# Feed-forward output product computed with tokens on partitions, with a broadcast row of scales replacing the turn back, plus the weight preparation that supplies the row

A Trainium2 kernel in raw Bass, reviewed for correctness before it was run.

## The reference

~~~python
import numpy as np
import jax
import jax.numpy as jnp
def _softmax(x, axis=-1):
    return jax.nn.softmax(x, axis=axis)
def _gelu(x):
    return jax.nn.gelu(x, approximate=True)
def _silu(x):
    return jax.nn.silu(x)
def _sigmoid(x):
    return jax.nn.sigmoid(x)
def _layernorm(x, axis=-1, eps=1e-05):
    m = jnp.mean(x, axis=axis, keepdims=True)
    v = jnp.var(x, axis=axis, keepdims=True)
    return (x - m) / jnp.sqrt(v + eps)
def _scatter_add(tgt, idx, src, axis=0):
    return tgt.at[idx].add(src)
def _segment_sum(src, seg, n):
    return jax.ops.segment_sum(src, seg, n)
kernel_name = 'mk_seq_preln_d1_jaxref_r4_96f8ed'
def setup_inputs(seed: int=0):
    np.random.seed(seed)
    _w = jnp.asarray
    def _L0_attn_setup():
        import jax, jax.numpy as jnp
        import numpy as np
        B, T, D = (2, 512, 256)
        H = 16
        HD = D // H
        WINDOW = 128
        N_GLOBAL = 1
        SCALE = 1.0 / np.sqrt(HD)
        def _attend_mask(T):
            idx = jnp.arange(T)
            dist = jnp.abs(idx[:, None] - idx[None, :])
            attend = dist <= WINDOW
            glb = idx < N_GLOBAL
            attend = attend | glb[:, None] | glb[None, :]
            return attend
        key = jax.random.key(seed)
        ks = jax.random.split(key, 5)
        scale_w = 1.0 / np.sqrt(D)
        return {'x': jax.random.normal(ks[0], (B, T, D), dtype=jnp.float32), 'Wq': jax.random.normal(ks[1], (D, D), dtype=jnp.float32) * scale_w, 'Wk': jax.random.normal(ks[2], (D, D), dtype=jnp.float32) * scale_w, 'Wv': jax.random.normal(ks[3], (D, D), dtype=jnp.float32) * scale_w, 'Wo': jax.random.normal(ks[4], (D, D), dtype=jnp.float32) * scale_w}
    _L0_attn_in = _L0_attn_setup()
    def _L0_ffn_setup():
        import jax, jax.numpy as jnp
        import numpy as np
        def _bitlinear(x, w_latent):
            scale = jax.lax.stop_gradient(jnp.clip(jnp.mean(jnp.abs(w_latent), axis=1, keepdims=True), 1e-05, None))
            tern = jnp.clip(jnp.round(w_latent / scale), -1.0, 1.0)
            w = w_latent + jax.lax.stop_gradient(tern - w_latent)
            return x @ (w * scale).T
        key = jax.random.key(seed)
        ks = jax.random.split(key, 6)
        dim, hidden, rank = (256, 1024, 16)
        B, S = (4, 1024)
        x = jax.random.normal(ks[0], (B, S, dim), dtype=jnp.float32)
        w_fc = 0.02 * jax.random.normal(ks[1], (hidden, dim), dtype=jnp.float32)
        w_proj = 0.02 * jax.random.normal(ks[2], (dim, hidden), dtype=jnp.float32)
        u = 0.02 * jax.random.normal(ks[3], (hidden, rank), dtype=jnp.float32)
        v = 0.02 * jax.random.normal(ks[4], (rank, dim), dtype=jnp.float32)
        fast_b = jax.random.normal(ks[5], (rank, rank), dtype=jnp.float32)
        gate = jnp.float32(0.05)
        return {'x': x, 'fast_b': fast_b, 'w_fc': w_fc, 'w_proj': w_proj, 'u': u, 'v': v, 'gate': gate}
    _L0_ffn_in = _L0_ffn_setup()
    _d = {'L0_attn_x': _L0_attn_in['x'], 'L0_attn_Wq': _L0_attn_in['Wq'], 'L0_attn_Wk': _L0_attn_in['Wk'], 'L0_attn_Wv': _L0_attn_in['Wv'], 'L0_attn_Wo': _L0_attn_in['Wo'], 'L0_ffn_fast_b': _L0_ffn_in['fast_b'], 'L0_ffn_w_fc': _L0_ffn_in['w_fc'], 'L0_ffn_w_proj': _L0_ffn_in['w_proj'], 'L0_ffn_u': _L0_ffn_in['u'], 'L0_ffn_v': _L0_ffn_in['v'], 'L0_ffn_gate': _L0_ffn_in['gate']}
    _x0 = _d['L0_attn_x']
    _d['L0_attn_x'] = jax.random.normal(jax.random.fold_in(jax.random.key(seed), 1), (4, 2048, 256), dtype=_x0.dtype)
    del _x0
    return _d
def reference(L0_attn_x, L0_attn_Wq, L0_attn_Wk, L0_attn_Wv, L0_attn_Wo, L0_ffn_fast_b, L0_ffn_w_fc, L0_ffn_w_proj, L0_ffn_u, L0_ffn_v, L0_ffn_gate):
    def _L0_attn_ref(x, Wq, Wk, Wv, Wo):
        import jax, jax.numpy as jnp
        import numpy as np
        B, T, D = (2, 512, 256)
        H = 16
        HD = D // H
        WINDOW = 128
        N_GLOBAL = 1
        SCALE = 1.0 / np.sqrt(HD)
        def _attend_mask(T):
            idx = jnp.arange(T)
            dist = jnp.abs(idx[:, None] - idx[None, :])
            attend = dist <= WINDOW
            glb = idx < N_GLOBAL
            attend = attend | glb[:, None] | glb[None, :]
            return attend
        Bb, Tt, Dd = x.shape
        q = (x @ Wq.T).reshape(Bb, Tt, H, HD).transpose(0, 2, 1, 3)
        k = (x @ Wk.T).reshape(Bb, Tt, H, HD).transpose(0, 2, 1, 3)
        v = (x @ Wv.T).reshape(Bb, Tt, H, HD).transpose(0, 2, 1, 3)
        attend = _attend_mask(Tt)
        logits = jnp.einsum('bhqd,bhkd->bhqk', q, k) * SCALE
        logits = jnp.where(attend[None, None, :, :], logits, -jnp.inf)
        weights = jax.nn.softmax(logits, axis=-1)
        weights = jnp.nan_to_num(weights)
        out = jnp.einsum('bhqk,bhkd->bhqd', weights, v)
        out = out.transpose(0, 2, 1, 3).reshape(Bb, Tt, Dd)
        return out @ Wo.T
    def _L0_ffn_ref(x, fast_b, w_fc, w_proj, u, v, gate):
        import jax, jax.numpy as jnp
        import numpy as np
        def _bitlinear(x, w_latent):
            scale = jax.lax.stop_gradient(jnp.clip(jnp.mean(jnp.abs(w_latent), axis=1, keepdims=True), 1e-05, None))
            tern = jnp.clip(jnp.round(w_latent / scale), -1.0, 1.0)
            w = w_latent + jax.lax.stop_gradient(tern - w_latent)
            return x @ (w * scale).T
        h = _bitlinear(x, w_fc) + gate * (x @ v.T @ fast_b.T @ u.T)
        r = jnp.maximum(h, 0.0)
        return _bitlinear(r * r, w_proj)
    x = L0_attn_x
    x = x + _L0_attn_ref(_layernorm(x, axis=-1), L0_attn_Wq, L0_attn_Wk, L0_attn_Wv, L0_attn_Wo)
    x = x + _L0_ffn_ref(_layernorm(x, axis=-1), L0_ffn_fast_b, L0_ffn_w_fc, L0_ffn_w_proj, L0_ffn_u, L0_ffn_v, L0_ffn_gate)
    return x
_drawn_inputs = setup_inputs
def setup_inputs(seed=0):
    import zlib
    import numpy as np
    out = dict(_drawn_inputs(seed))
    spreads = {}
    factors = {'L0_ffn_fast_b': 8.0, 'L0_ffn_u': 8.0, 'L0_ffn_v': 8.0}
    for name, (base, spread) in spreads.items():
        noise = np.random.default_rng([zlib.crc32(name.encode()), seed]).standard_normal(out[name].shape)
        drawn = base * np.exp(spread * noise) if base else spread * noise
        out[name] = jnp.asarray(drawn.astype(out[name].dtype))
    for name, factor in factors.items():
        out[name] = (out[name] * factor).astype(out[name].dtype)
    return out
~~~

## The kernel before

This version passed the check below.

Parts that the change does not touch are left out, as marked.

~~~python
from contextlib import ExitStack
import numpy as np
import concourse.bass as bass
from concourse import mybir
ACT = mybir.ActivationFunctionType
ALU = mybir.AluOpType
AX = mybir.AxisListType
F32 = mybir.dt.float32
F32R = mybir.dt.float32r
BF16 = mybir.dt.bfloat16
P = 128
B, T, D = 4, 2048, 256
H, HD = 16, 16
HID = 1024
RANK = 16
MH = HID // P
N = B * T
KT = D // P
GT = 512
TB = GT // P
G = N // GT
GB = T // GT
VW = HD + 1
VROW = H * VW
EPS = 1e-5
QSCALE = 1.0 / float(np.sqrt(HD))
NEG = -3.0e38
ROUND = 4
DMA = 16
HIGH, MID, LOW = 0, 1, 2
PLACE = ({LOW: 0, MID: 1, HIGH: 2}, {HIGH: 0, MID: 1, LOW: 2})
SLOTS = 6
SINGLES = ((MID, HIGH, HIGH), (HIGH, MID, HIGH))
SLOT_ROWS = SLOTS * HD
SHIFT_ROWS = 3
NQ = 4
UPG = H // NQ
UNITS = G * UPG
UPB = GB * UPG
P0_BUFS = 2 * UPG
WIN = GT + 2 * P
# ... lines 42 to 79 left out
class Norm:
    STEPS = 9
    def __init__(self, nc, ctx, name):
        def sb(n, shape):
            return ctx.enter_context(nc.sbuf_tensor(f"{name}_{n}", shape, F32))
# ... lines 85 to 92 left out
        self.s_step = ctx.enter_context(nc.semaphore(f"{name}_step"))
        self.s_sd = ctx.enter_context(nc.semaphore(f"{name}_sd"))
        self.s_back = ctx.enter_context(nc.semaphore(f"{name}_back"))
# ... lines 96 to 137 left out
def stage_project(nc, x, weights, qk_dram, kf_dram, va_dram):
    with ExitStack() as ctx:
        def sb(name, shape, dt=F32):
            return ctx.enter_context(nc.sbuf_tensor(f"p_{name}", shape, dt))
        def sem(name):
            return ctx.enter_context(nc.semaphore(f"p_{name}"))
# ... lines 144 to 155 left out
        banks = [ctx.enter_context(nc.psum_tensor(f"p_bank{i}", [P, GT], F32)) for i in range(8)]
# ... lines 157 to 166 left out
        STORES = 2 * KT + 2
        x_v = x.rearrange("b (g t p) d -> (b g) p t d", t=TB, p=P)
        LN, LT, LP = 1, 2, 3
# ... lines 170 to 250 left out
        def _(act):
            for w in range(3):
                act.wait_ge(s_wt, w + 1)
                act.activation(wt_hi[:, w].rearrange("p k n -> p (k n)"), banks[w][:], ACT.Copy).then_inc(s_whi, 1)
            def mid(q, u):
                act.wait_ge(s_rest, q.g * 4 + u + 1)
                act.activation(parts[:, q.par, u, PLACE[u // KT][MID], :], rest[:, u, :], ACT.Copy).then_inc(s_mid, 1)
            def body(at):
                q = at(LP)
                if q:
                    wait(act, s_out[q.par], q.half * DMA * STORES)
                for u in range(2 * KT):
                    if q:
# ... lines 264 to 266 left out
                        act.activation(parts[:, q.par, u, PLACE[u // KT][HIGH], :], qk_bank[u][:], ACT.Copy,
                                       scale=QSCALE if u < KT else 1.0).then_inc(s_high, 1)
                    if u == KT and (t := at(LT)):
                        wait(act, s_v, (t.g - 2) * 2 + 2)
                        for k in range(KT):
                            act.wait_ge(s_t, t.g * KT + k + 1)
                            act.activation(xt_hi[:, t.par, k, :], t_bank[k][:], ACT.Copy).then_inc(s_hi, 1)
                    if q and u:
                        mid(q, u - 1)
# ... lines 276 to 290 left out
        def _(dve):
# ... lines 292 to 297 left out
            def body(at):
                q = at(LP)
                for u in range(2 * KT):
                    if q:
                        dve.wait_ge(s_high, q.g * 4 + u + 1)
                        wait(dve, s_low, (q.g - 1) * 4 + u + 1)
                        dve.scalar_tensor_tensor(out=rest[:, u, :], in0=qk_bank[u][:],
                                                 scalar=QSCALE if u < KT else 1.0,
                                                 in1=parts[:, q.par, u, PLACE[u // KT][HIGH], :],
                                                 op0=ALU.mult, op1=ALU.subtract).then_inc(s_rest, 1)
                    if u == KT and (t := at(LT)):
                        for k in range(KT):
                            dve.wait_ge(s_hi, t.g * KT + k + 1)
                            dve.tensor_tensor(xt_lo[:, t.par, k, :], t_bank[k][:],
                                              xt_hi[:, t.par, k, :].bitcast(F32), ALU.subtract).then_inc(s_lo, 1)
                    if u == 1 and (t := at(LN)):
                        dve.wait_ge(s_x[t.ring], (t.turn + 1) * DMA)
                        norm.front(dve, xb[:, t.ring], t)
                if q := at(LN):
# ... lines 317 to 347 left out
SCORE_TILES = ((0, 0, 1, 0, 3), (0, 3, -1, 0, 1),
               (1, 0, 0, 0, 2), (1, 2, 3, 2, 2),
               (2, 0, 4, 3, 1), (2, 1, 2, 1, 3))
HEAD_COLS = 3 * GT
CUT_LOW = ((0, 1), (6, 1), (8, 2))
CUT_HIGH = ((2, 2), (5, 1), (11, 1))
SUM_ORDER = (1, 2, 0, 3, -1, 4)
CHUNK = 2 * GT
CHUNKS = NQ * HEAD_COLS // CHUNK
TILES = NQ * TB
TURN_OF_M, TURN_OF_S, TURN_BANKS = 3, TILES + 1, 3
TURN_OF_TILE = tuple(j if j < TURN_OF_M else j + 1 for j in range(TILES))
TILE_OF_TURN = {k: j for j, k in enumerate(TURN_OF_TILE)}
TURNS = TILES + 2
assert TURNS % TURN_BANKS == 0
L_KEY0, L_MAX, L_SHIFT, L_SCORE, L_SUM, L_OUT, L_STORE = 2, 3, 4, 6, 7, 8, 9
AFTER_TILE = (
# ... lines 365 to 370 left out
def stage_attend(nc, qk_dram, va_dram, o_dram):
    with ExitStack() as ctx:
        def sb(name, shape, dt=F32):
            return ctx.enter_context(nc.sbuf_tensor(f"a_{name}", shape, dt))
        def sem(name):
            return ctx.enter_context(nc.semaphore(f"a_{name}"))
# ... lines 377 to 400 left out
        score = [ctx.enter_context(nc.psum_tensor(f"a_score{i}", [P, CHUNK], F32)) for i in range(2)]
        sum_bank = ctx.enter_context(nc.psum_tensor("a_sum", [P, GT], F32))
        turn = [ctx.enter_context(nc.psum_tensor(f"a_turn{i}", [P, GT], F32)) for i in range(TURN_BANKS)]
# ... lines 404 to 418 left out
        LOADS = 2 * (1 + len(SINGLES[0]))
# ... lines 420 to 465 left out
        def _(pool):
# ... lines 467 to 478 left out
            for g in range(2):
                for q in range(UPG):
                    pool.memset(kw[g][q][SLOT_ROWS:rows, :, :], 1.0).then_inc(s_ones, 1)
                    pool.wait_ge(s_ones, g * UPG + q + 1)
            exp_turn = Turn(pool, s_exp, "exp_turn", CHUNKS // 2, CHUNKS // 2)
# ... lines 484 to 493 left out
            def body(at):
                if u := at(L_SCORE):
                    pool.wait_ge(s_p0, u.n + 1)
                    if u.gi == 0:
                        pool.tensor_tensor(p0[:, u.p0], p0[:, u.p0], gate0[:], ALU.mult).then_inc(s_gate, 1)
                        pool.wait_ge(s_gate, u.batch * UPG + u.hq + 1)
                        pool.wait_ge(s_v0[u.hq], (u.batch + 1) * DMA)
                    wait(pool, s_num, u.n - 3)
                    values = v0[:, u.hq * NQ * VW:(u.hq + 1) * NQ * VW].rearrange("p (h e) -> p h e", h=NQ)
                    pool.tensor_tensor(
                        t0[:, u.hq], values[:, :, 0:HD].unsqueeze(1).broadcast_to([P, TB, NQ, HD]),
                        p0[:, u.p0].rearrange("p h t -> p t h").unsqueeze(3).broadcast_to([P, TB, NQ, HD]),
                        ALU.mult).then_inc(s_t0, 1)
                if u := at(L_SHIFT):
                    pool.wait_ge(s_m_read, u.n + 1)
# ... lines 509 to 521 left out
                if u := at(L_STORE):
# ... lines 523 to 527 left out
                    pool.tensor_tensor(o, num[:, u.upar], rden[:, u.upar].unsqueeze(3).broadcast_to([P, TB, NQ, HD]),
                                       ALU.mult).then_inc(s_o, 1)
            march(pool, body, L_STORE)
        @block.tensor
        def _(pe):
            pe.wait_ge(s_init, 4)
            pe.wait_ge(s_pool, 2)
            def body(at):
# ... lines 536 to 567 left out
                def max_tile(j):
# ... lines 569 to 584 left out
                    pe.matmul(turn[k % TURN_BANKS][:, hi:hi + 1], lhs, k0[0:SLOT_ROWS, key:key + 1],
                              start=True, stop=True).then_inc(s_tile, 1)
                def score_bank(n):
                    if not us:
# ... lines 589 to 640 left out
        def _(act):
            def body(at):
                if u := at(L_STORE):
# ... lines 644 to 646 left out
                    act.activation(turned[:, u.upar],
                                   turn[TURN_OF_S % TURN_BANKS][:].rearrange("p (t h e) -> p t h e", t=TB, h=NQ)
                                   [:, :, :, 0:VW], ACT.Copy).then_inc(s_s_read, 1)
                if u := at(L_OUT):
                    act.wait_ge(s_sum, u.n + 1)
                    wait(act, s_s, u.n - 1)
                    act.activation(sums[:, u.upar, :], sum_bank[:], ACT.Copy).then_inc(s_sumout, 1)
                us, ud = at(L_SCORE), at(L_SHIFT)
                for c in range(CHUNKS):
# ... lines 656 to 666 left out
                    if ud and c == 3:
                        act.wait_ge(s_shift, ud.n * 3 + 1)
                        act.activation(shift[:, ud.upar, MID, :], rest[:], ACT.Copy).then_inc(s_shift, 1)
                    if ud and c == 1:
                        t_in = turn[TURN_OF_M % TURN_BANKS][0:TILES, 0:P]
# ... lines 672 to 674 left out
                        act.activation(shift[:, ud.upar, HIGH, :], t_in, ACT.Copy, scale=-1.0)
                        act.activation(neg[:], t_in, ACT.Copy, scale=-1.0).then_inc(s_m_read, 1)
            march(act, body, L_STORE)
        @block.vector
        def _(dve):
# ... lines 680 to 686 left out
            def body(at):
# ... lines 688 to 707 left out
                if uo:
                    wait(dve, s_o, uo.n - 1)
                    dve.wait_ge(s_s_read, uo.n + 1)
                    dve.tensor_tensor(den[:, uo.upar], turned[:, uo.upar, :, :, HD],
                                      p0[:, uo.p0].rearrange("p h t -> p t h"), ALU.add).then_inc(s_den, 1)
                if ux:
                    dve.wait_ge(s_tile_read, ux.n * TILES + TILES)
# ... lines 715 to 731 left out
class Weights:
    def __init__(self, nc, ctx):
        def sb(name, shape, dt=F32):
            return ctx.enter_context(nc.sbuf_tensor(f"w_{name}", shape, dt))
        self.ident = sb("ident", [P, P])
        self.wo_hi, self.wo_lo = sb("wo_hi", [P, KT, D], F32R), sb("wo_lo", [P, KT, D], F32R)
        self.w1_hi, self.w1_lo = sb("w1_hi", [P, KT, HID], F32R), sb("w1_lo", [P, KT, HID], F32R)
        self.w2_t = sb("w2_t", [P, MH, D], F32R)
        self.mag2 = sb("mag2", [P, KT])
def stage_row_zero(nc, qk_dram, kf_dram, va_dram, o_dram, wo, fast_b, w_fc, w_proj, u, v, gate, weights):
    CH = T // GT
    NB = T // P
    QR = 32
    RUN = 32
    with ExitStack() as ctx:
        def sb(name, shape, dt=F32):
            return ctx.enter_context(nc.sbuf_tensor(f"z_{name}", shape, dt))
        def sem(name):
            return ctx.enter_context(nc.semaphore(f"z_{name}"))
# ... lines 751 to 757 left out
        EARLY = B - 1
# ... lines 759 to 770 left out
        wo_in = sb("wo_in", [P, KT, D])
        w1_in = sb("w1_in", [P, MH, D])
        w1_low = sb("w1_low", [P, MH, D])
        w2_in = sb("w2_in", [P, KT, HID])
        w2_tern = sb("w2_tern", [P, KT, HID])
        mag1, half1, nhalf1 = sb("mag1", [P, MH]), sb("half1", [P, MH]), sb("nhalf1", [P, MH])
        half2, nhalf2 = sb("half2", [P, KT]), sb("nhalf2", [P, KT])
        u_in, u_t = sb("u_in", [P, MH, RANK]), sb("u_t", [P, P])
        u_m = sb("u_m", [P, MH, P])
        tile_of = sb("tile_of", [P, MH])
        fb_t = sb("fb_t", [RANK, RANK])
        fb_rep = sb("fb_rep", [RANK, MH, RANK])
        v_in = sb("v_in", [RANK, D])
        gate_c = sb("gate", [P, 1])
        low_v = sb("low_v", [P, D])
        ident, wo_hi, wo_lo, w1_hi, w1_lo, w2_t, mag2 = (
            weights.ident, weights.wo_hi, weights.wo_lo, weights.w1_hi, weights.w1_lo, weights.w2_t, weights.mag2)
        psum = ctx.enter_context(nc.psum_tensor("z_psum", [P, 8, GT], F32))
        banks = [psum[:, i, :] for i in range(8)]
        scores, turned, sums, total = psum[:, 0:4, :].rearrange("p a n -> p (a n)"), psum[:, 4:6, :], banks[6], banks[7]
        s_q, s_k, s_v, s_pool = sem("q"), sem("k"), [sem("v_first"), sem("v_last")], sem("pool")
        s_qd, s_sc, s_max, s_exp = sem("qd"), sem("sc"), sem("max"), sem("exp")
        s_turn, s_wt, s_sum, s_pick, s_tot, s_row, s_out = (
            sem("turn"), sem("wt"), sem("sum"), sem("pick"), sem("tot"), sem("row"), sem("out"))
        s_in, s_w1in, s_w2in, s_wpool = sem("weights_in"), sem("w1_in"), sem("w2_in"), sem("weights_pool")
        s_prep, s_wolo, s_pt, s_pc = sem("prep"), sem("wo_lo"), sem("prep_turned"), sem("prep_copied")
        s_m1, s_low, s_w1, s_w1hi = sem("low_v"), sem("low"), sem("w1"), sem("w1_hi")
        s_scale, s_tern = sem("scale"), sem("ternary")
        WEIGHTS = 5
        block = ctx.enter_context(nc.Block())
        @block.sync
        def _(sp):
            for dst, src, sem_in in (
                    (w1_in[:], w_fc.rearrange("(m p) k -> p m k", p=P), s_w1in),
# ... lines 805 to 828 left out
        def _(pool):
            identity(pool, ident[:], s_wpool)
            block_mask(pool, tile_of[:], MH, RANK, 0, [s_wpool, 2])
            pool.wait_ge(s_wpool, 5)
            count = [s_pool, 0]
            for k in range(KT):
# ... lines 835 to 842 left out
        POOL_DONE = 3 * (KT + 1) + 5
        @block.vector
        def _(dve):
            def ternary(w, tern, mag, half, nhalf, width, n, steps, terns):
                dve.tensor_reduce(mag[:], w[:], AX.X, ALU.add, apply_absolute_value=True).then_inc(s_scale, 1)
                dve.wait_ge(s_scale, steps + 1)
                dve.tensor_scalar(mag[:], mag[:], 1.0 / width, 1e-5, ALU.mult, ALU.max).then_inc(s_scale, 1)
                dve.wait_ge(s_scale, steps + 2)
                dve.tensor_scalar(half[:], mag[:], 0.5, None, ALU.mult)
                dve.tensor_scalar(nhalf[:], mag[:], -0.5, None, ALU.mult).then_inc(s_scale, 1)
                dve.wait_ge(s_scale, steps + 3)
                for m in range(n):
                    dve.tensor_scalar(tern[:, m, :], w[:, m, :], nhalf[:, m:m + 1], None, ALU.is_lt).then_inc(s_tern, 1)
                dve.wait_ge(s_tern, terns + n)
                for m in range(n):
                    ins = dve.scalar_tensor_tensor(out=tern[:, m, :], in0=w[:, m, :], scalar=half[:, m:m + 1],
                                                   in1=tern[:, m, :], op0=ALU.is_gt, op1=ALU.subtract)
                    ins.then_inc(s_tern, 1)
                dve.wait_ge(s_tern, terns + 2 * n)
            dve.wait_ge(s_w1in, DMA)
            ternary(w1_in, w1_low, mag1, half1, nhalf1, D, MH, 0, 0)
            dve.wait_ge(s_in, WEIGHTS * DMA)
            dve.tensor_copy(fb_rep[:], fb_t[:].unsqueeze(1).broadcast_to([RANK, MH, RANK])).then_inc(s_prep, 1)
            dve.wait_ge(s_m1, 1)
            dve.tensor_scalar(low_v[:], banks[2][:, 0:D], gate_c[:, 0:1], None, ALU.mult).then_inc(s_m1, 1)
            dve.wait_ge(s_pc, 1)
            dve.tensor_tensor(wo_lo[:].rearrange("p k n -> p (k n)"), banks[0][:],
                              wo_hi[:].bitcast(F32).rearrange("p k n -> p (k n)"), ALU.subtract).then_inc(s_wolo, 1)
            for m in range(MH):
                if m % 2 == 0:
                    dve.wait_ge(s_low, m // 2 + 1)
                dve.scalar_tensor_tensor(out=w1_low[:, m, :], in0=w1_low[:, m, :], scalar=mag1[:, m:m + 1],
                                         in1=banks[4 + m // 2][:, m % 2 * D:(m % 2 + 1) * D],
                                         op0=ALU.mult, op1=ALU.add).then_inc(s_w1, 1)
            dve.wait_ge(s_w2in, DMA)
            ternary(w2_in, w2_tern, mag2, half2, nhalf2, HID, KT, 3, 2 * MH)
            for n in range(4):
                k, c = n // 2, n % 2 * GT
                dve.wait_ge(s_w1hi, n + 1)
                dve.tensor_tensor(w1_lo[:, k, c:c + GT], banks[n][:], w1_hi[:, k, c:c + GT].bitcast(F32),
                                  ALU.subtract).then_inc(s_pc, 1)
            dve.memset(qd[:], 0.0).then_inc(s_qd, 1)
            dve.wait_ge(s_q, KT * B * DMA)
            dve.wait_ge(s_pool, POOL_DONE)
            dve.tensor_tensor(q0[:], qp[0], qp[1], ALU.add).then_inc(s_qd, 1)
            dve.wait_ge(s_qd, 2)
            dve.tensor_tensor(q0[:], q0[:], qp[2], ALU.add).then_inc(s_qd, 1)
            dve.wait_ge(s_qd, 3)
            for k in range(KT):
# ... lines 892 to 894 left out
            dve.wait_ge(s_sc, 1)
            dve.tensor_reduce(nmax[:], scores[:], AX.X, ALU.max, negate=True).then_inc(s_max, 1)
            dve.wait_ge(s_exp, 1)
            dve.reciprocal(rden[:], den[:]).then_inc(s_max, 1)
# ... lines 899 to 904 left out
            dve.scalar_tensor_tensor(out=picked[:].rearrange("p h e -> p (h e)"), in0=sums[:, 0:VROW],
                                     scalar=rden[:, 0:1], in1=own[:].rearrange("p h e -> p (h e)"),
                                     op0=ALU.mult, op1=ALU.mult).then_inc(s_pick, 1)
            dve.wait_ge(s_tot, 1)
            dve.tensor_copy(row[:], total[0:B, 0:VROW].rearrange("b (h e) -> b h e", h=H)[:, :, 0:HD]
                            ).then_inc(s_row, 1)
        @block.scalar
        def _(act):
            act.wait_ge(s_pt, 1)
            act.activation(wo_hi[:].rearrange("p k n -> p (k n)"), banks[0][:], ACT.Copy).then_inc(s_pc, 1)
            act.wait_ge(s_pt, 2)
            act.activation(u_t[:], banks[1][:, 0:P], ACT.Copy).then_inc(s_pc, 1)
            act.wait_ge(s_pc, 2)
            for m in range(MH):
                act.activation(u_m[:, m, :], u_t[:], ACT.Copy, scale=tile_of[:, m:m + 1]).then_inc(s_pc, 1)
            for n in range(4):
                act.wait_ge(s_pt, 2 + n + 1)
                k, c = n // 2, n % 2 * GT
                act.activation(w1_hi[:, k, c:c + GT], banks[n][:], ACT.Copy).then_inc(s_w1hi, 1)
            for n in range(4):
                act.wait_ge(s_pt, 6 + n + 1)
                act.activation(w2_t[:, 2 * n:2 * n + 2, :].rearrange("p a b -> p (a b)"), banks[4 + n][:], ACT.Copy
                               ).then_inc(s_pc, 1)
            act.wait_ge(s_max, 1)
            act.activation(w[:], scores[:], ACT.Exp, bias=nmax[:, 0:1], accum_out=den[:, 0:1]).then_inc(s_exp, 1)
        @block.tensor
        def _(pe):
            pe.wait_ge(s_wpool, 5)
            pe.wait_ge(s_in, WEIGHTS * DMA)
            for k in range(KT):
# ... lines 935 to 937 left out
            ins.then_inc(s_pt, 1)
            pe.transpose(banks[1][:, 0:P], u_in[:].rearrange("p m r -> p (m r)"), ident[:]).then_inc(s_pt, 1)
            pe.wait_ge(s_prep, 1)
            pe.matmul(banks[2][:, 0:D], fb_rep[:].rearrange("a m b -> a (m b)"), v_in[:],
                      start=True, stop=True).then_inc(s_m1, 1)
            pe.wait_ge(s_m1, 2)
            pe.wait_ge(s_pc, 2 + MH)
# ... lines 945 to 950 left out
            for n in range(4):
# ... lines 952 to 957 left out
                ins.then_inc(s_pt, 1)
            pe.wait_ge(s_tern, 2 * (MH + KT))
            for n in range(4):
                for i in range(2):
                    for m in range(KT):
                        ins = pe.transpose(banks[4 + n][:, i * D + m * P:i * D + m * P + P],
                                           w2_tern[:, m, (2 * n + i) * P:(2 * n + i + 1) * P], ident[:])
                ins.then_inc(s_pt, 1)
            pe.wait_ge(s_pc, 2 + MH + 4 + 4)
            pe.wait_ge(s_qd, 3 + KT * B)
            pe.wait_ge(s_k, B * DMA)
            for c in range(CH):
                for k in range(KT):
                    for b in range(B):
                        ins = pe.matmul(scores[QR * b:QR * b + QR, c * GT:(c + 1) * GT], qd[:, k, b, :],
                                        kf[:, b, k, c * GT:(c + 1) * GT], start=(k == 0), stop=(k == KT - 1))
# ... lines 974 to 983 left out
                pe.wait_ge(s_v[pair // 2], 2 * DMA)
                for n in range(NB):
                    for b in (pair, pair + 1):
                        ins = pe.matmul(sums[QR * b:QR * b + QR, 0:VROW], wt[:, n, QR * b:QR * b + QR],
                                        va[b][:, n, :], start=(n == 0), stop=(n == NB - 1))
            ins.then_inc(s_sum, 1)
            pe.wait_ge(s_pick, 1)
            pe.matmul(total[0:B, 0:VROW], seq_of[:], picked[:].rearrange("p h e -> p (h e)"),
                      start=True, stop=True).then_inc(s_tot, 1)
def stage_feed(nc, x, o_dram, weights, out):
    with ExitStack() as ctx:
        def sb(name, shape, dt=F32):
            return ctx.enter_context(nc.sbuf_tensor(f"f_{name}", shape, dt))
        def sem(name):
            return ctx.enter_context(nc.semaphore(f"f_{name}"))
        ident, wo_hi, wo_lo, w1_hi, w1_lo, w2_t, mag2 = (
            weights.ident, weights.wo_hi, weights.wo_lo, weights.w1_hi, weights.w1_lo, weights.w2_t, weights.mag2)
        ob = sb("o", [P, 2, TB, D])
        ot_hi, ot_lo = sb("o_t_hi", [P, KT, GT], F32R), sb("o_t_lo", [P, KT, GT], F32R)
        xb = sb("x", [P, 4, TB, D])
        xn = sb("xn", [P, TB, D])
        xt_hi, xt_lo = sb("xt_hi", [P, 2, KT, GT], F32R), sb("xt_lo", [P, 2, KT, GT], F32R)
        r = sb("relu", [P, 4, GT])
        r2 = sb("square", [P, 4, GT])
        r2_hi, r2_lo = sb("square_hi", [P, 4, GT], F32R), sb("square_lo", [P, 4, GT], F32R)
        yt = sb("y_t", [P, KT, GT])
        banks = [ctx.enter_context(nc.psum_tensor(f"f_bank{i}", [P, GT], F32)) for i in range(8)]
        t_bank, a_bank, h_bank, y_bank = banks[0:2], banks[2:4], banks[4:6], banks[6:8]
        norm = Norm(nc, ctx, "n2")
        s_o, s_x = [sem("o_in0"), sem("o_in1")], [sem(f"x_in{i}") for i in range(4)]
        s_ot, s_oth, s_otc, s_a, s_x1 = sem("o_turned"), sem("o_high"), sem("o_low"), sem("attn"), sem("x1")
        s_xt, s_hi, s_lo = sem("xn_turned"), sem("xt_hi"), sem("xt_lo")
        s_h, s_r, s_sq, s_r2hi, s_r2lo = sem("hidden"), sem("relu"), sem("square"), sem("square_hi"), sem("square_lo")
        s_y, s_yc, s_back, s_fin = sem("y"), sem("y_copied"), sem("y_back"), sem("final")
        s_out = [sem(f"out{i}") for i in range(4)]
        x_v = x.rearrange("b (g t p) d -> (b g) p t d", t=TB, p=P)
        out_v = out.rearrange("b (g t p) d -> (b g) p t d", t=TB, p=P)
        block = ctx.enter_context(nc.Block())
        LA, LX, LF, LB = 1, 2, 3, 4
        TURN_O, ACT_O, DVE_O = 3, 3, 2
        @block.sync
        def _(sp):
            def body(at):
                if q := at(LB):
                    sp.wait_ge(s_fin, q.g * KT + KT)
                    sp.dma_start(out_v[bass.ds(q.g, 1)].rearrange("a p t d -> (a p) t d"), xb[:, q.ring]
                                 ).then_inc(s_out[q.ring], DMA)
                if q := at(0):
                    wait(sp, s_ot, (q.g - 2) * KT + KT)
                    sp.dma_start(ob[:, q.par], o_dram[bass.ds(q.g * GT, GT), :]
                                 .rearrange("(t p) d -> p t d", p=P)).then_inc(s_o[q.par], DMA)
                    wait(sp, s_out[q.ring], q.turn * DMA)
                    sp.dma_start(xb[:, q.ring], x_v[bass.ds(q.g, 1)].rearrange("a p t d -> (a p) t d")
                                 ).then_inc(s_x[q.ring], DMA)
            sweep(sp, body, LB)
            for i in range(4):
# ... lines 1040 to 1048 left out
                                           ).then_inc(s_sq, 1)
            sweep(pool, body, LB)
        @block.tensor
        def _(pe):
            def body(at):
                qa, qx, qf, qb = at(LA), at(LX), at(LF), at(LB)
                def back():
                    if not qb:
                        return
                    pe.wait_ge(s_yc, qb.g * KT + KT)
                    for c in range(2):
                        if qf:
                            pe.wait_ge(s_lo, qf.g * KT + c + 1)
                        wait(pe, s_fin, qb.g * KT)
                        for t in range(2):
                            for m in range(KT):
                                ins = pe.transpose(t_bank[c][:, t * D + m * P:t * D + m * P + P],
                                                   yt[:, m, (2 * c + t) * P:(2 * c + t + 1) * P], ident[:])
                        ins.then_inc(s_back, 1)
                def turn_o():
                    if not qa:
                        return
                    pe.wait_ge(s_o[qa.par], (qa.half + 1) * DMA)
                    for k in range(KT):
                        if qb:
                            pe.wait_ge(s_fin, qb.g * KT + k + 1)
                        else:
                            wait(pe, s_lo, (qa.g - 2) * KT + k + 1)
                            wait(pe, s_otc, (qa.g - 1) * KT + k + 1)
                        for t in range(TB):
                            ins = pe.transpose(t_bank[k][:, t * P:t * P + P], ob[:, qa.par, t, k * P:k * P + P],
                                               ident[:])
                        ins.then_inc(s_ot, 1)
                def turn_norm():
                    if not qx:
                        return
                    pe.wait_ge(norm.s_back, norm.done(qx))
                    for k in range(KT):
                        if qa:
                            pe.wait_ge(s_otc, qa.g * KT + k + 1)
                        elif qb:
                            pe.wait_ge(s_fin, qb.g * KT + k + 1)
                        for t in range(TB):
                            ins = pe.transpose(t_bank[k][:, t * P:t * P + P], xn[:, t, k * P:k * P + P], ident[:])
                        ins.then_inc(s_xt, 1)
                def attention_product():
                    if not qa:
                        return
                    pe.wait_ge(s_otc, qa.g * KT + KT)
                    for c in range(2):
                        wait(pe, s_x1, (qa.g - 1) * 2 + c + 1)
                        for t in range(2):
                            cut = slice((2 * c + t) * P, (2 * c + t + 1) * P)
# ... lines 1102 to 1106 left out
                def hidden(j):
                    if not qf:
                        return
                    if j == 0:
                        pe.wait_ge(s_lo, qf.g * KT + KT)
                    wait(pe, s_r, qf.g * MH + j - 1)
                    three_pass(pe, h_bank[j % 2][:], [w1_hi[:, k, j * P:j * P + P] for k in range(KT)],
                               [w1_lo[:, k, j * P:j * P + P] for k in range(KT)],
                               [xt_hi[:, qf.par, k, :] for k in range(KT)],
                               [xt_lo[:, qf.par, k, :] for k in range(KT)]).then_inc(s_h, 1)
                def output(j):
                    if not qf:
                        return
                    pe.wait_ge(s_r2lo, qf.g * MH + j + 1)
                    for m in range(KT):
                        if j == 0:
                            wait(pe, s_yc, (qf.g - 1) * KT + m + 1)
                        wt = w2_t[:, j, m * P:m * P + P]
                        pe.matmul(y_bank[m][:], wt, r2_hi[:, j % 4, :], start=(j == 0), stop=False)
                        ins = pe.matmul(y_bank[m][:], wt, r2_lo[:, j % 4, :], start=False, stop=(j == MH - 1))
                    ins.then_inc(s_y, 1)
                hidden(0)
                hidden(1)
                back()
                for j in range(2, MH):
                    hidden(j)
                    if j == TURN_O:
                        turn_o()
                    output(j - 2)
                turn_norm()
# ... lines 1137 to 1141 left out
        def _(act):
            def squares(q, j):
                wait(act, s_y, q.g * MH + j + 1 - 4)
                act.activation(r[:, j % 4, :], h_bank[j % 2][:], ACT.Relu).then_inc(s_r, 1)
                act.wait_ge(s_r, q.g * MH + j + 1)
                act.activation(r2_hi[:, j % 4, :], r[:, j % 4, :], ACT.Square).then_inc(s_r2hi, 1)
            def body(at):
                qa, qx, qf, qb = at(LA), at(LX), at(LF), at(LB)
                for j in range(MH):
                    if qf:
                        act.wait_ge(s_h, qf.g * MH + j + 1)
                        wait(act, s_sq, qf.g * MH + j + 1 - 4)
                        squares(qf, j)
                    if j == ACT_O and qa:
                        for k in range(KT):
                            act.wait_ge(s_ot, qa.g * KT + k + 1)
                            wait(act, s_a, (qa.g - 1) * 2 + 2)
                            act.activation(ot_hi[:, k, :], t_bank[k][:], ACT.Copy).then_inc(s_oth, 1)
                    if j == 3 and qx:
                        norm.root(act, qx)
                if qx:
                    for k in range(KT):
                        act.wait_ge(s_xt, qx.g * KT + k + 1)
                        wait(act, s_h, (qx.g - 2) * MH + MH)
                        act.activation(xt_hi[:, qx.par, k, :], t_bank[k][:], ACT.Copy).then_inc(s_hi, 1)
                if qf:
                    act.wait_ge(s_y, qf.g * MH + MH)
                    wait(act, s_back, (qf.g - 1) * KT + KT)
                    for m in range(KT):
                        act.activation(yt[:, m, :], y_bank[m][:], ACT.Copy, scale=mag2[:, m:m + 1]).then_inc(s_yc, 1)
            sweep(act, body, LB)
        @block.vector
        def _(dve):
            norm.begin(dve)
            def low_of_squares(q, j):
                dve.wait_ge(s_r2hi, q.g * MH + j + 1)
                dve.wait_ge(s_sq, q.g * MH + j + 1)
                dve.tensor_tensor(r2_lo[:, j % 4, :], r2[:, j % 4, :], r2_hi[:, j % 4, :].bitcast(F32), ALU.subtract
                                  ).then_inc(s_r2lo, 1)
            def body(at):
                qa, qx, qf, qb = at(LA), at(LX), at(LF), at(LB)
                for j in range(MH):
                    if qf:
                        low_of_squares(qf, j)
                    if j == 0 and qb:
                        for c in range(2):
                            dve.wait_ge(s_back, qb.g * KT + c + 1)
                            rows = xb[:, qb.ring, 2 * c:2 * c + 2, :].rearrange("p t d -> p (t d)")
                            dve.tensor_tensor(rows, t_bank[c][:], rows, ALU.add).then_inc(s_fin, 1)
                    if j == DVE_O and qa:
                        for k in range(KT):
                            dve.wait_ge(s_oth, qa.g * KT + k + 1)
                            dve.tensor_tensor(ot_lo[:, k, :], t_bank[k][:], ot_hi[:, k, :].bitcast(F32),
                                              ALU.subtract).then_inc(s_otc, 1)
                    if j == 1 and qx:
                        dve.wait_ge(s_x1, qx.g * 2 + 2)
                        norm.front(dve, xb[:, qx.ring], qx)
                    if j == 3 and qx:
                        wait(dve, s_xt, (qx.g - 1) * KT + KT)
                        norm.back(dve, xb[:, qx.ring], xn[:], qx)
                if qx:
                    for k in range(KT):
                        dve.wait_ge(s_hi, qx.g * KT + k + 1)
                        dve.tensor_tensor(xt_lo[:, qx.par, k, :], t_bank[k][:],
                                          xt_hi[:, qx.par, k, :].bitcast(F32), ALU.subtract).then_inc(s_lo, 1)
                if qa:
                    dve.wait_ge(s_x[qa.ring], (qa.turn + 1) * DMA)
                    for c in range(2):
                        dve.wait_ge(s_a, qa.g * 2 + c + 1)
                        rows = xb[:, qa.ring, 2 * c:2 * c + 2, :].rearrange("p t d -> p (t d)")
                        dve.tensor_tensor(rows, a_bank[c][:], rows, ALU.add).then_inc(s_x1, 1)
            sweep(dve, body, LB)
def layer(nc, x, wq, wk, wv, wo, fast_b, w_fc, w_proj, u, v, gate, out):
    qk_dram = nc.dram_tensor("qk_parts", [2, D, 3, N], BF16, kind="Internal").ap()
    kf_dram = nc.dram_tensor("k_whole", [D, N], F32, kind="Internal").ap()
    va_dram = nc.dram_tensor("v_ones", [N, VROW], F32, kind="Internal").ap()
    o_dram = nc.dram_tensor("attention", [N, D], F32, kind="Internal").ap()
# ... lines 1219 to 1224 left out
_INS = ["x", "Wq", "Wk", "Wv", "Wo", "fast_b", "w_fc", "w_proj", "u", "v", "gate"]
def kernel(**inputs):
# ... lines 1227 to 1230 left out
    for name in _INS:
# ... lines 1232 to 1236 left out
        args.append(nc.dram_tensor(f"in_{name}", a.shape, mybir.dt.from_np(a.dtype), kind="ExternalInput").ap())
    out = nc.dram_tensor("out", (B, T, D), F32, kind="ExternalOutput").ap()
# ... lines 1239 to 1242 left out
~~~

## The change

The second feed-forward product now uses the squared activations as the stationary operand and the ternary weights as the moving one, so its result lands with tokens on partitions and needs no transposes back. The per-output scale, formerly a per-partition column, becomes a row repeated on every partition. It is built once in the row-zero stage by multiplying a matrix of ones with diagonal matrices of the scales. VectorE multiplies the output bank by that row and adds the residual, while the two turning banks lose one user and the first turn moves one step earlier. To make room, the prepared `u_m` shares memory with the softmax row `w`.

~~~diff
--- before.py
+++ after.py
@@ -736,9 +736,9 @@
         self.ident = sb("ident", [P, P])
         self.wo_hi, self.wo_lo = sb("wo_hi", [P, KT, D], F32R), sb("wo_lo", [P, KT, D], F32R)
         self.w1_hi, self.w1_lo = sb("w1_hi", [P, KT, HID], F32R), sb("w1_lo", [P, KT, HID], F32R)
         self.w2_t = sb("w2_t", [P, MH, D], F32R)
-        self.mag2 = sb("mag2", [P, KT])
+        self.mag_row = sb("mag_row", [P, 2 * D])
 def stage_row_zero(nc, qk_dram, kf_dram, va_dram, o_dram, wo, fast_b, w_fc, w_proj, u, v, gate, weights):
     CH = T // GT
     NB = T // P
     QR = 32
@@ -773,19 +773,21 @@
         w1_low = sb("w1_low", [P, MH, D])
         w2_in = sb("w2_in", [P, KT, HID])
         w2_tern = sb("w2_tern", [P, KT, HID])
         mag1, half1, nhalf1 = sb("mag1", [P, MH]), sb("half1", [P, MH]), sb("nhalf1", [P, MH])
-        half2, nhalf2 = sb("half2", [P, KT]), sb("nhalf2", [P, KT])
+        mag2, half2, nhalf2 = sb("mag2", [P, KT]), sb("half2", [P, KT]), sb("nhalf2", [P, KT])
+        mag_diag = sb("mag_diag", [P, KT, P])
+        ones = sb("ones", [P, P])
         u_in, u_t = sb("u_in", [P, MH, RANK]), sb("u_t", [P, P])
-        u_m = sb("u_m", [P, MH, P])
+        u_m = w[:, 0:MH * P].rearrange("p (m q) -> p m q", m=MH)
         tile_of = sb("tile_of", [P, MH])
         fb_t = sb("fb_t", [RANK, RANK])
         fb_rep = sb("fb_rep", [RANK, MH, RANK])
         v_in = sb("v_in", [RANK, D])
         gate_c = sb("gate", [P, 1])
         low_v = sb("low_v", [P, D])
-        ident, wo_hi, wo_lo, w1_hi, w1_lo, w2_t, mag2 = (
-            weights.ident, weights.wo_hi, weights.wo_lo, weights.w1_hi, weights.w1_lo, weights.w2_t, weights.mag2)
+        ident, wo_hi, wo_lo, w1_hi, w1_lo, w2_t, mag_row = (
+            weights.ident, weights.wo_hi, weights.wo_lo, weights.w1_hi, weights.w1_lo, weights.w2_t, weights.mag_row)
         psum = ctx.enter_context(nc.psum_tensor("z_psum", [P, 8, GT], F32))
         banks = [psum[:, i, :] for i in range(8)]
         scores, turned, sums, total = psum[:, 0:4, :].rearrange("p a n -> p (a n)"), psum[:, 4:6, :], banks[6], banks[7]
         s_q, s_k, s_v, s_pool = sem("q"), sem("k"), [sem("v_first"), sem("v_last")], sem("pool")
@@ -794,9 +796,9 @@
             sem("turn"), sem("wt"), sem("sum"), sem("pick"), sem("tot"), sem("row"), sem("out"))
         s_in, s_w1in, s_w2in, s_wpool = sem("weights_in"), sem("w1_in"), sem("w2_in"), sem("weights_pool")
         s_prep, s_wolo, s_pt, s_pc = sem("prep"), sem("wo_lo"), sem("prep_turned"), sem("prep_copied")
         s_m1, s_low, s_w1, s_w1hi = sem("low_v"), sem("low"), sem("w1"), sem("w1_hi")
-        s_scale, s_tern = sem("scale"), sem("ternary")
+        s_scale, s_tern, s_mag = sem("scale"), sem("ternary"), sem("mag_row")
         WEIGHTS = 5
         block = ctx.enter_context(nc.Block())
         @block.sync
         def _(sp):
@@ -858,8 +860,10 @@
                     ins = dve.scalar_tensor_tensor(out=tern[:, m, :], in0=w[:, m, :], scalar=half[:, m:m + 1],
                                                    in1=tern[:, m, :], op0=ALU.is_gt, op1=ALU.subtract)
                     ins.then_inc(s_tern, 1)
                 dve.wait_ge(s_tern, terns + 2 * n)
+            dve.memset(ones[:], 1.0)
+            dve.wait_ge(s_wpool, 2)
             dve.wait_ge(s_w1in, DMA)
             ternary(w1_in, w1_low, mag1, half1, nhalf1, D, MH, 0, 0)
             dve.wait_ge(s_in, WEIGHTS * DMA)
             dve.tensor_copy(fb_rep[:], fb_t[:].unsqueeze(1).broadcast_to([RANK, MH, RANK])).then_inc(s_prep, 1)
@@ -875,8 +879,11 @@
                                          in1=banks[4 + m // 2][:, m % 2 * D:(m % 2 + 1) * D],
                                          op0=ALU.mult, op1=ALU.add).then_inc(s_w1, 1)
             dve.wait_ge(s_w2in, DMA)
             ternary(w2_in, w2_tern, mag2, half2, nhalf2, HID, KT, 3, 2 * MH)
+            for m in range(KT):
+                ins = dve.tensor_scalar(mag_diag[:, m, :], ident[:], mag2[:, m:m + 1], None, ALU.mult)
+            ins.then_inc(s_mag, 1)
             for n in range(4):
                 k, c = n // 2, n % 2 * GT
                 dve.wait_ge(s_w1hi, n + 1)
                 dve.tensor_tensor(w1_lo[:, k, c:c + GT], banks[n][:], w1_hi[:, k, c:c + GT].bitcast(F32),
@@ -924,8 +931,10 @@
             for n in range(4):
                 act.wait_ge(s_pt, 6 + n + 1)
                 act.activation(w2_t[:, 2 * n:2 * n + 2, :].rearrange("p a b -> p (a b)"), banks[4 + n][:], ACT.Copy
                                ).then_inc(s_pc, 1)
+            act.wait_ge(s_mag, 2)
+            act.activation(mag_row[:], banks[7][:], ACT.Copy).then_inc(s_mag, 1)
             act.wait_ge(s_max, 1)
             act.activation(w[:], scores[:], ACT.Exp, bias=nmax[:, 0:1], accum_out=den[:, 0:1]).then_inc(s_exp, 1)
         @block.tensor
         def _(pe):
@@ -963,8 +972,14 @@
                         ins = pe.transpose(banks[4 + n][:, i * D + m * P:i * D + m * P + P],
                                            w2_tern[:, m, (2 * n + i) * P:(2 * n + i + 1) * P], ident[:])
                 ins.then_inc(s_pt, 1)
             pe.wait_ge(s_pc, 2 + MH + 4 + 4)
+            pe.wait_ge(s_mag, 1)
+            for c in range(2):
+                for m in range(KT):
+                    ins = pe.matmul(banks[7][:, c * D + m * P:c * D + m * P + P], ones[:], mag_diag[:, m, :],
+                                    start=True, stop=True)
+            ins.then_inc(s_mag, 1)
             pe.wait_ge(s_qd, 3 + KT * B)
             pe.wait_ge(s_k, B * DMA)
             for c in range(CH):
                 for k in range(KT):
@@ -986,8 +1001,9 @@
                     for b in (pair, pair + 1):
                         ins = pe.matmul(sums[QR * b:QR * b + QR, 0:VROW], wt[:, n, QR * b:QR * b + QR],
                                         va[b][:, n, :], start=(n == 0), stop=(n == NB - 1))
             ins.then_inc(s_sum, 1)
+            pe.wait_ge(s_mag, 3)
             pe.wait_ge(s_pick, 1)
             pe.matmul(total[0:B, 0:VROW], seq_of[:], picked[:].rearrange("p h e -> p (h e)"),
                       start=True, stop=True).then_inc(s_tot, 1)
 def stage_feed(nc, x, o_dram, weights, out):
@@ -995,33 +1011,33 @@
         def sb(name, shape, dt=F32):
             return ctx.enter_context(nc.sbuf_tensor(f"f_{name}", shape, dt))
         def sem(name):
             return ctx.enter_context(nc.semaphore(f"f_{name}"))
-        ident, wo_hi, wo_lo, w1_hi, w1_lo, w2_t, mag2 = (
-            weights.ident, weights.wo_hi, weights.wo_lo, weights.w1_hi, weights.w1_lo, weights.w2_t, weights.mag2)
+        ident, wo_hi, wo_lo, w1_hi, w1_lo, w2_t, mag_row = (
+            weights.ident, weights.wo_hi, weights.wo_lo, weights.w1_hi, weights.w1_lo, weights.w2_t, weights.mag_row)
         ob = sb("o", [P, 2, TB, D])
         ot_hi, ot_lo = sb("o_t_hi", [P, KT, GT], F32R), sb("o_t_lo", [P, KT, GT], F32R)
         xb = sb("x", [P, 4, TB, D])
         xn = sb("xn", [P, TB, D])
         xt_hi, xt_lo = sb("xt_hi", [P, 2, KT, GT], F32R), sb("xt_lo", [P, 2, KT, GT], F32R)
         r = sb("relu", [P, 4, GT])
         r2 = sb("square", [P, 4, GT])
         r2_hi, r2_lo = sb("square_hi", [P, 4, GT], F32R), sb("square_lo", [P, 4, GT], F32R)
-        yt = sb("y_t", [P, KT, GT])
+        scaled = sb("scaled", [P, 2, 2 * D])
         banks = [ctx.enter_context(nc.psum_tensor(f"f_bank{i}", [P, GT], F32)) for i in range(8)]
         t_bank, a_bank, h_bank, y_bank = banks[0:2], banks[2:4], banks[4:6], banks[6:8]
         norm = Norm(nc, ctx, "n2")
         s_o, s_x = [sem("o_in0"), sem("o_in1")], [sem(f"x_in{i}") for i in range(4)]
         s_ot, s_oth, s_otc, s_a, s_x1 = sem("o_turned"), sem("o_high"), sem("o_low"), sem("attn"), sem("x1")
         s_xt, s_hi, s_lo = sem("xn_turned"), sem("xt_hi"), sem("xt_lo")
         s_h, s_r, s_sq, s_r2hi, s_r2lo = sem("hidden"), sem("relu"), sem("square"), sem("square_hi"), sem("square_lo")
-        s_y, s_yc, s_back, s_fin = sem("y"), sem("y_copied"), sem("y_back"), sem("final")
+        s_y, s_yc, s_fin = sem("y"), sem("y_scaled"), sem("final")
         s_out = [sem(f"out{i}") for i in range(4)]
         x_v = x.rearrange("b (g t p) d -> (b g) p t d", t=TB, p=P)
         out_v = out.rearrange("b (g t p) d -> (b g) p t d", t=TB, p=P)
         block = ctx.enter_context(nc.Block())
         LA, LX, LF, LB = 1, 2, 3, 4
-        TURN_O, ACT_O, DVE_O = 3, 3, 2
+        TURN_O, ACT_O, DVE_O = 2, 2, 2
         @block.sync
         def _(sp):
             def body(at):
                 if q := at(LB):
@@ -1051,31 +1067,16 @@
         @block.tensor
         def _(pe):
             def body(at):
                 qa, qx, qf, qb = at(LA), at(LX), at(LF), at(LB)
-                def back():
-                    if not qb:
-                        return
-                    pe.wait_ge(s_yc, qb.g * KT + KT)
-                    for c in range(2):
-                        if qf:
-                            pe.wait_ge(s_lo, qf.g * KT + c + 1)
-                        wait(pe, s_fin, qb.g * KT)
-                        for t in range(2):
-                            for m in range(KT):
-                                ins = pe.transpose(t_bank[c][:, t * D + m * P:t * D + m * P + P],
-                                                   yt[:, m, (2 * c + t) * P:(2 * c + t + 1) * P], ident[:])
-                        ins.then_inc(s_back, 1)
                 def turn_o():
                     if not qa:
                         return
                     pe.wait_ge(s_o[qa.par], (qa.half + 1) * DMA)
                     for k in range(KT):
-                        if qb:
-                            pe.wait_ge(s_fin, qb.g * KT + k + 1)
-                        else:
-                            wait(pe, s_lo, (qa.g - 2) * KT + k + 1)
+                        if isinstance(qa.g, int) and qa.g < 2:
                             wait(pe, s_otc, (qa.g - 1) * KT + k + 1)
+                        wait(pe, s_lo, (qa.g - 2) * KT + k + 1)
                         for t in range(TB):
                             ins = pe.transpose(t_bank[k][:, t * P:t * P + P], ob[:, qa.par, t, k * P:k * P + P],
                                                ident[:])
                         ins.then_inc(s_ot, 1)
@@ -1085,10 +1086,10 @@
                     pe.wait_ge(norm.s_back, norm.done(qx))
                     for k in range(KT):
                         if qa:
                             pe.wait_ge(s_otc, qa.g * KT + k + 1)
-                        elif qb:
-                            pe.wait_ge(s_fin, qb.g * KT + k + 1)
+                        else:
+                            wait(pe, s_lo, (qx.g - 1) * KT + k + 1)
                         for t in range(TB):
                             ins = pe.transpose(t_bank[k][:, t * P:t * P + P], xn[:, t, k * P:k * P + P], ident[:])
                         ins.then_inc(s_xt, 1)
                 def attention_product():
@@ -1117,18 +1118,20 @@
                 def output(j):
                     if not qf:
                         return
                     pe.wait_ge(s_r2lo, qf.g * MH + j + 1)
-                    for m in range(KT):
+                    for c in range(2):
                         if j == 0:
-                            wait(pe, s_yc, (qf.g - 1) * KT + m + 1)
-                        wt = w2_t[:, j, m * P:m * P + P]
-                        pe.matmul(y_bank[m][:], wt, r2_hi[:, j % 4, :], start=(j == 0), stop=False)
-                        ins = pe.matmul(y_bank[m][:], wt, r2_lo[:, j % 4, :], start=False, stop=(j == MH - 1))
+                            wait(pe, s_yc, (qf.g - 1) * 2 + c + 1)
+                        for t in range(2):
+                            cut, y = slice((2 * c + t) * P, (2 * c + t + 1) * P), y_bank[c][:, t * D:t * D + D]
+                            pe.matmul(y, r2_hi[:, j % 4, cut], w2_t[:, j, :], start=(j == 0 and t == 0), stop=False,
+                                      skip_group_check=True)
+                            ins = pe.matmul(y, r2_lo[:, j % 4, cut], w2_t[:, j, :], start=False, stop=(j == MH - 1),
+                                            skip_group_check=True)
                     ins.then_inc(s_y, 1)
                 hidden(0)
                 hidden(1)
-                back()
                 for j in range(2, MH):
                     hidden(j)
                     if j == TURN_O:
                         turn_o()
@@ -1163,13 +1166,8 @@
                     for k in range(KT):
                         act.wait_ge(s_xt, qx.g * KT + k + 1)
                         wait(act, s_h, (qx.g - 2) * MH + MH)
                         act.activation(xt_hi[:, qx.par, k, :], t_bank[k][:], ACT.Copy).then_inc(s_hi, 1)
-                if qf:
-                    act.wait_ge(s_y, qf.g * MH + MH)
-                    wait(act, s_back, (qf.g - 1) * KT + KT)
-                    for m in range(KT):
-                        act.activation(yt[:, m, :], y_bank[m][:], ACT.Copy, scale=mag2[:, m:m + 1]).then_inc(s_yc, 1)
             sweep(act, body, LB)
         @block.vector
         def _(dve):
             norm.begin(dve)
@@ -1179,16 +1177,19 @@
                 dve.tensor_tensor(r2_lo[:, j % 4, :], r2[:, j % 4, :], r2_hi[:, j % 4, :].bitcast(F32), ALU.subtract
                                   ).then_inc(s_r2lo, 1)
             def body(at):
                 qa, qx, qf, qb = at(LA), at(LX), at(LF), at(LB)
+                if qb:
+                    dve.wait_ge(s_y, qb.g * MH + MH)
+                    for c in range(2):
+                        dve.tensor_tensor(scaled[:, c], y_bank[c][:], mag_row[:], ALU.mult).then_inc(s_yc, 1)
+                    for c in range(2):
+                        dve.wait_ge(s_yc, qb.g * 2 + c + 1)
+                        rows = xb[:, qb.ring, 2 * c:2 * c + 2, :].rearrange("p t d -> p (t d)")
+                        dve.tensor_tensor(rows, scaled[:, c], rows, ALU.add).then_inc(s_fin, 1)
                 for j in range(MH):
                     if qf:
                         low_of_squares(qf, j)
-                    if j == 0 and qb:
-                        for c in range(2):
-                            dve.wait_ge(s_back, qb.g * KT + c + 1)
-                            rows = xb[:, qb.ring, 2 * c:2 * c + 2, :].rearrange("p t d -> p (t d)")
-                            dve.tensor_tensor(rows, t_bank[c][:], rows, ALU.add).then_inc(s_fin, 1)
                     if j == DVE_O and qa:
                         for k in range(KT):
                             dve.wait_ge(s_oth, qa.g * KT + k + 1)
                             dve.tensor_tensor(ot_lo[:, k, :], t_bank[k][:], ot_hi[:, k, :].bitcast(F32),
~~~

## The check

The check is the build for the chip, then a run in the instruction-level simulator with its race detector on. The run must end, and the outputs must be finite and agree with the reference within bounds. The ways it can end:

A. it passes
B. a data race: two accesses to the same memory (SBUF, PSUM or DRAM) that nothing orders, a PSUM bank conflict among them
C. a semaphore race: a wait that different increments can meet, or an increment or clear that is not ordered with a wait and can change what the wait sees
D. deadlock or hang: instructions wait on each other for ever, whether the build finds the cycle, the simulator stops, or the run times out
E. NaN or inf turns up in an output or on the way
F. wrong values: finite, but they differ from the reference by more than the check allows
G. a read of memory that was never written or still holds another tile's data, or an access out of bounds
H. the build refuses the kernel: no space, an operand or instruction that the hardware rules do not allow, or a check of the builder such as low-precision accumulation
I. the chip stops the program with an error

## The review, before the run

**Accumulation in `y_bank`.** This place deserves the least trust. Each bank holds two token blocks of 256 columns, and only `start=(j == 0 and t == 0)` starts a group.
- The Trainium skill (PSUM page) says a start clears the written bits of the whole 2 KiB bank on the quadrants written, and that a later matmul without start overwrites where the bit is clear.
- In order: t=0 high starts, t=0 low adds, t=1 high finds clear bits and overwrites, t=1 low adds. From j=1 on, every matmul adds. A start on t=1 would have been harmless at j=0 too, because t=0 would be summed by then but with its bits cleared for j=1; leaving it out is what keeps t=0 intact.
- The half-bank groups stay open together and each has its own stop at j = MH - 1, so `skip_group_check=True` is needed here. That the builder accepts this keyword is not shown elsewhere in the visible code.

**`y_bank` handover.** `s_y` rises 8 per group. VectorE waits `qb.g * MH + MH`, which is the last output of the previous step. PE at j=0 waits `(qf.g - 1) * 2 + c + 1` on `s_yc`, which rises once per bank read. For group 0 the values are -1 and 0, so there is no wait. Safe.

**`scaled`.** The read after write is covered by `dve.wait_ge(s_yc, qb.g * 2 + c + 1)`. Reuse in the next step comes after the `s_y` wait. That wait depends on `s_r2lo` increments VectorE made after the old add, so it is ordered.

**`t_bank`, with `back()` gone.**
- `turn_o` of group g follows the norm turn of group g-2 and waits `s_lo` at `(qa.g - 2) * KT + k + 1`. `xt_lo` itself waited for `s_hi`, so both readers are done.
- For g=1 no norm turn came before, and the `s_otc` wait gives 1 and 2. For g=0 nothing is needed.
- `turn_norm` waits for this step's `s_otc`. Without `qa` (step 17, group 15) it waits `s_lo` at 29 and 30, which is group 14. Safe.

**Deadlock.**
- PE runs hidden 0, 1, 2, then `turn_o`, then output 0.
- ScalarE at `ACT_O` = 2 needs hidden 2 and `s_ot`, and both come before output 0.
- VectorE scales the previous group before `low_of_squares(0)`, needing only the previous step's output 7. Output 0 then needs `s_yc` and `s_r2lo`, and both become available.
- Hidden 3 then feeds ScalarE at j=3 and the norm root. No cycle.

**`xb` and `s_fin`.** There are two increments per group, and SP still waits `q.g * KT + KT`. The rows were last read by the norm two steps earlier, and `s_y` is downstream of that.

**Row-zero bank 7.**
- PE writes it after `s_pc` = 2+8+4+4 = 18, so the `w2_t` copies are done.
- `s_mag` is a strict chain: VectorE 1, PE 2, ScalarE 3. Each later increment follows a wait for the earlier one.
- `total` reuses bank 7 only after `pe.wait_ge(s_mag, 3)`.
- Scores, turned and sums use banks 0–6.
- ScalarE waits for 2 before `s_max`, and PE reaches that increment before the scores. No cycle.

**`ones`, `mag_diag`, `ident`.** VectorE waits `s_wpool` 2; `block_mask` starts counting at 2, so the identity is finished there. The `ones` memset and the first diagonal precede the counted instruction on the same in-order engine.

**`u_m` over `w`.** It takes 1024 columns of a row that receives the 2048-column `scores`. PE's reads end before `s_low`. VectorE waits for `s_low` long before it raises `s_max`, which gates the `Exp` into `w`. Ordered. The declaration of `w` is not shown, but the float32 transposes make float32 likely.

**Space.** Row zero gives up 4096 bytes per partition and gains 2048+1024+512, so it shrinks. The feed stage stays near 119 KiB.

**Shapes and numerics.**
- `ones.T @ diag` gives `mag2[j, m]` at column m*P+j, repeated for the two token blocks.
- `w2_t[:, j, :]` is [hidden, 256], and `cut` picks tokens (2c+t)*128+p, matching the rows of `xb`.
- Scaling the same high-plus-low sum in fp32 keeps the accuracy.
- The multiply has one PSUM input.

Chances: A 86%, B 4%, C 1%, D 2%, E 1%, F 2%, G 1%, H 3%, I 0%.

Forecast: A.

## The result

The version passed the check.

## An earlier try

An earlier version of this change gave wrong values:

~~~text
output 0 (4, 2048, 256): relative error 2.155e-01 (under 2e-2 is asked for); farthest at (1, 895, 239): -17.251846313476562 for 0.35296130180358887
~~~

From that version to this one:

~~~diff
--- before.py
+++ after.py
@@ -1118,19 +1118,19 @@
                 def output(j):
                     if not qf:
                         return
                     pe.wait_ge(s_r2lo, qf.g * MH + j + 1)
                     for c in range(2):
                         if j == 0:
                             wait(pe, s_yc, (qf.g - 1) * 2 + c + 1)
                         for t in range(2):
                             cut, y = slice((2 * c + t) * P, (2 * c + t + 1) * P), y_bank[c][:, t * D:t * D + D]
-                            pe.matmul(y, r2_hi[:, j % 4, cut], w2_t[:, j, :], start=(j == 0), stop=False,
+                            pe.matmul(y, r2_hi[:, j % 4, cut], w2_t[:, j, :], start=(j == 0 and t == 0), stop=False,
                                       skip_group_check=True)
                             ins = pe.matmul(y, r2_lo[:, j % 4, cut], w2_t[:, j, :], start=False, stop=(j == MH - 1),
                                             skip_group_check=True)
                     ins.then_inc(s_y, 1)
                 hidden(0)
                 hidden(1)
                 for j in range(2, MH):
                     hidden(j)
                     if j == TURN_O:
~~~

## Which parts matter

Each of these was run through the same check:

- the change without its part at lines 1073 to 1126 (from `if qb:`) of the kernel before: gave wrong values ("output 0 (4, 2048, 256): relative error 1.382e+00 (under 2e-2 is asked for); farthest at (2, 1621, 151): 50.521480560302734 for -27.30830955505371")

## Why

**Start flags in `y_bank`.** This place decides the result. Each 2 KiB bank collects two token blocks of 256 columns, t=0 and t=1, over eight trips of j.

By the Trainium skill's page "PSUM — Partial Sum Buffer", a start clears the written bits of the whole bank on the quadrants written but leaves the data. A later matmul without start then overwrites where the bit is clear.

With `start=(j == 0 and t == 0)`, trip j=0 goes as follows in one bank:
- the t=0 high product clears the bank's bits and writes its columns;
- the t=0 low product adds;
- the t=1 high product finds clear bits and overwrites the old group's data;
- the t=1 low product adds.

No start follows in that group, so trips 1 to 7 add everywhere.

The earlier try differed only in `start=(j == 0)`. There the t=1 start clears the bits of the finished t=0 columns. At j=1 the t=0 high product overwrites, and the j=0 share, 128 of 1024 hidden units, is lost.

That version gave relative error 2.155e-01. Its farthest row, 895, is 383 within its group of 512, hence block 2, which is c=1, t=0: the half this account predicts. One row is weak support alone; the one-line difference between failing and passing versions carries the proof.

The four `mag_row` matmuls also share a bank and all use `start=True`. That is safe because each product is complete in one matmul, and clearing bits does not touch data.

**Layout on both sides.** `cut` takes tokens (2c+t)·128+p, which are the rows in `xb[:, qb.ring, 2 * c:2 * c + 2, :]`. `mag_row` repeats the 256 scales for both blocks. The run that kept the old PE text of lines 1073 to 1126 put output features on partitions while VectorE used the new reading. It gave relative error 1.382e+00. That run also kept the old waits in `turn_o` and `turn_norm`, so it does not test the waits separately.

**Handover of `y_bank`.** VectorE waits `qb.g * MH + MH`, the eighth output of the group. PE's first output of the next group waits `(qf.g - 1) * 2 + c + 1` on `s_yc`, raised once per bank read. That wait is not the only order here: VectorE waits for both `s_yc` counts of the previous group before `low_of_squares(qf, 0)`, so PE's wait `pe.wait_ge(s_r2lo, qf.g * MH + j + 1)` at j=0 already comes after both bank reads.

**`t_bank` without `back()`.** `turn_o` of group g follows the norm turn of group g-2, so it waits `s_lo` at `(qa.g - 2) * KT + k + 1`. For g=1 that gives -1 and 0, and the `s_otc` wait for 1 and 2 takes over. When `qa` has run out, group 15's norm turn waits `s_lo` at 29 and 30, the end of group 14.

**Row zero.** `pe.wait_ge(s_pc, 2 + MH + 4 + 4)` is 18, the total of all increments, so bank 7's last `w2_t` copy is done before the scale matmuls. `s_mag` rises by 1 on VectorE, then PE, then ScalarE, each after the one before. `u_m` shares `w`; the `Exp` that overwrites it waits for `s_max`, which VectorE raises after its `s_low` waits.

**Not settled.** No run removes a single wait, so which of them are necessary is not shown. Nor is it shown whether moving `TURN_O` and `ACT_O` to 2 was needed.

## On a chip

The bank-wide clearing that the accumulation depends on is measured on trn2 by the Trainium skill's page "PSUM — Partial Sum Buffer", so that rule should carry over. The same page says a bank collision completes with an error status and can return wrong data, so the semaphore order must hold under real timing as well. Nothing shown settles the float32r numerics or the speed on a chip.

## The review in hindsight

The forecast was right, and the step that decided it was tracing j=0 matmul by matmul through `y_bank`: start, add, overwrite on clear bits, add. The review also put this place first as deserving the least trust, and the earlier try confirms that choice.

One sentence is flawed: "A start on t=1 would have been harmless at j=0 too, because t=0 would be summed by then but with its bits cleared for j=1; leaving it out is what keeps t=0 intact." Its opening calls harmless what its end calls damaging. The data does survive trip j=0, but the next high product into those columns overwrites it. The earlier try had exactly that start and failed with wrong values. Stated cleanly, the sentence would have named the one slip that really happened.

The hand counts for `s_yc`, `s_lo`, `s_otc` and `s_mag` agree with the code shown. Those on `s_low` and `s_wpool` rest partly on lines left out, and the pass is consistent with them.

## What to carry to other kernels

When several accumulations share a PSUM bank and stay open across a loop, count the starts per bank and 32-partition quadrant, not per output slice: where the slices cover the same quadrants in disjoint columns, give the start to the first matmul issued there alone, and check that the first matmul of each other slice finds clear bits. Trace two trips, since a second start leaves the other slice's data intact and the loss appears at that slice's next matmul without start. Several starts in one bank do not lose sums in this way when every product there is complete in one matmul. When an operand swap changes which axis lies on partitions, change producer and consumer together.
